# A change to a kernel

A Trainium2 kernel in raw Bass. Each change is traced through the code before it is run; then its result is given, and at the end why.

## The inputs

From the reference program:

~~~python
kernel_name = 'mk_flamingo_gated_d1_seqx_r4_d9e327'
~~~

The reference program's inputs, by name, type and shape:

~~~text
x: float32 [16, 512, 256]
ctx_512: float32 [16, 64, 128]
g_xattn: float32 [1]
g_ffn: float32 [1]
L0_xattn_Wk: float32 [256, 256]
L0_xattn_bk: float32 [256]
L0_xattn_Wq: float32 [256, 256]
L0_xattn_bq: float32 [256]
L0_xattn_Wv: float32 [256, 256]
L0_xattn_bv: float32 [256]
L0_xattn_Wck: float32 [128, 256]
L0_xattn_bck: float32 [256]
L0_xattn_Wcq: float32 [256, 256]
L0_xattn_bcq: float32 [256]
L0_xattn_Wcv: float32 [128, 256]
L0_xattn_bcv: float32 [256]
L0_xattn_Wp: float32 [256, 256]
L0_xattn_bp: float32 [256]
L0_ffn_router_w: float32 [256, 16]
L0_ffn_router_bias: float32 [16]
L0_ffn_expert_gate_w: float32 [15, 256, 128]
L0_ffn_expert_up_w: float32 [15, 256, 128]
L0_ffn_expert_down_w: float32 [15, 128, 256]
L0_ffn_conv_w: float32 [128, 256, 3]
L0_ffn_shared_up_w: float32 [256, 128]
L0_ffn_shared_down_w: float32 [128, 256]
~~~

## The kernel

This version passes the check below. Parts that the changes do not touch are left out, as marked.

~~~python
from contextlib import ExitStack
import concourse.bass as bass
from concourse import mybir
ALU = mybir.AluOpType
ACT = mybir.ActivationFunctionType
F32 = mybir.dt.float32
BF16 = mybir.dt.bfloat16
I32 = mybir.dt.int32
U32 = mybir.dt.uint32
AX = mybir.AxisListType.X
P = 128
HEAD_GROUP = 4
# ... lines 13 to 36 left out
        before = self.start(kind, 1) - self.credit
# ... lines 38 to 40 left out
ROUTE_STEPS = {(0, 5): ("stats", 0), (0, 6): ("stats", 1), (0, 7): ("stats", 2), (0, 8): ("stats", 3), (0, 10): "aggregate", (0, 14): "normalise", (0, 23): "max", (1, 0): "shift", (1, 2): "sum",
               (1, 3): "invert", (1, 4): "probs", (1, 5): "top", (1, 6): "index", (1, 7): "as float",
               (1, 8): "hot", (1, 9): "both", (1, 10): "weigh", (1, 13): "own rows", (1, 14): "at",
# ... lines 44 to 51 left out
def attention_phase(nc, x, ctx, g_xattn, W, x1s, g_ffn, router_w, router_bias, turned, rows, keep, ffn, scratch, out):
    B, T, C = x.shape
    TC, CC = ctx.shape[1:]
    H, D = 16, C // 16
    E, N = router_w.shape[1], B * T
    KC, QT = C // P, T // P
# ... lines 58 to 63 left out
    RING = 3
# ... lines 65 to 92 left out
    def scalar_units(kind):
        prev, cur, nxt = PARTS[kind]
        out = []
        for c in range(KC):
            if nxt and c == 0:
                out += [("xT", t) for t in range(QT)]
# ... lines 99 to 142 left out
    assert len(scalar_units("mid")) % RING == 0
# ... lines 144 to 153 left out
    with ExitStack() as st:
        def sb(name, shape, dt=F32):
            return st.enter_context(nc.sbuf_tensor(name, shape, dt))
        def sem(name):
            return st.enter_context(nc.semaphore(name))
        banks_s = [st.enter_context(nc.psum_tensor(f"scalar_bank{i}", [P, 512], F32)) for i in range(RING)]
        banks_v = [st.enter_context(nc.psum_tensor(f"vector_bank{i}", [P, 512], F32)) for i in range(RING)]
# ... lines 161 to 175 left out
        ident = sb("ident", [P, P])
# ... lines 177 to 204 left out
        yc = [sb(f"yc{g}", [P, QT, HEAD_GROUP, D]) for g in range(2)]
        yT = sb("yT", [P, KC, T])
        xr = sb("xr", [P, QT, C])
        xn2 = [sb(f"xn2{i}", [P, QT, ROW]) for i in range(2)]
# ... lines 209 to 211 left out
        before, ones = sb("before", [P, P], BF16), sb("ones", [P, P], BF16)
# ... lines 213 to 220 left out
        both = sb("both", [P, QT, E], BF16)
# ... lines 222 to 224 left out
        running = sb("running", [P, E])
# ... lines 226 to 234 left out
        setup_vec = sem("setup_vec")
        setup_pe = sem("setup_pe")
        gate_ready = sem("gate_ready")
        scalar_filled = sem("scalar_filled")
        scalar_drained = sem("scalar_drained")
        vector_filled = sem("vector_filled")
        vector_drained = sem("vector_drained")
        pv_filled = sem("pv_filled")
        pv_drained = sem("pv_drained")
        norm_step = sem("norm_step")
        masked = sem("masked")
        y_added = sem("y_added")
        split_done = sem("split_done")
        h_ready = sem("h_ready")
        r_ready = sem("r_ready")
        m_ready = sem("m_ready")
        msplit_done = sem("msplit_done")
        msplit_step = sem("msplit_step")
        x_in = sem("x_in")
        ctx_in = sem("ctx_in")
        xr_in = sem("xr_in")
        xres_ready = sem("xres_ready")
        stats_ready = sem("stats_ready")
        mv_ready = sem("mv_ready")
        rstd_step = sem("rstd_step")
        rstd_ready = sem("rstd_ready")
        xn_ready = sem("xn_ready")
        scr_written = sem("scr_written")
        low_ready, cols_written = sem("low_ready"), [sem(f"cols_written{i}") for i in range(2)]
        stack_in = [[sem(f"stack_in{c}{pair}") for pair in range(HU // 2)] for c in range(KC)]
        m_stored = sem("m_stored")
        m_in = [[sem(f"m_in{c}{g}") for g in range(2)] for c in range(KC)]
        x1_stored = sem("x1_stored")
        route_loaded, route_pool, route_vec = sem("route_loaded"), sem("route_pool"), sem("route_vec")
        gate2_ready, ids_ready, twin_ready = sem("gate2_ready"), sem("ids_ready"), sem("twin_ready")
        stats2_ready, mv2_ready, rstd2_step, rstd2_ready = sem("stats2"), sem("mv2"), sem("rstd2_step"), sem("rstd2")
        xn2_ready, turned_saved = sem("xn2_ready"), sem("turned_saved")
        logits_shifted, logits_exp, route_step = sem("logits_shifted"), sem("logits_exp"), sem("route_step")
        hot_ready, slot_ready, scattered = sem("hot_ready"), sem("slot_ready"), sem("scattered")
        ROUTE_LOADS = 2 + QT
        NFIRST, NW = 8, 14
        def stack_count(pair, n):
            return 16 * 7 * (n - pair % 2)
        RANKS = (VU.upto("post", B, ("rk",)) - 1) % RING
# ... lines 279 to 285 stand in the diff
        memory = dict(inputs=[flat.rearrange("p (k t) -> p k t", k=KC) for flat in (
                          xt[:, :, :].rearrange("p t c -> p (t c)"), xn[:, :, :].rearrange("p t c -> p (t c)"),
                          xnT[:, :, :].rearrange("p k t -> p (k t)"), flat_parts[:, 0:KC * T])],
                      sums=[y[:, :, :, :].rearrange("p t h d -> p t (h d)"),
                            yT[:, :, :].rearrange("p k t -> p (k t)").rearrange("p (t c) -> p t c", c=C), xr[:, :, :],
                            xT2[:, :, :].rearrange("p k t -> p (k t)").rearrange("p (t c) -> p t c", c=C)],
                      hidden=usum_all, tanh=wv[:, :, :].rearrange("p k c -> p (k c)"),
                      raw=bv[:, :, :, :].rearrange("p k t c -> p (k t c)"), conv=flat_parts[:, QT * C:],
                      dense=wq_all[:, :, :, :, :].rearrange("p n k c d -> p (n k c d)"),
                      got=[pt[g][:, :, :].rearrange("p a b -> p (a b)") for g in range(2)], ident=ident, gate=gate2,
                      banks_t=banks_s[0:2], banks_d=[pv_self, pv_cross],
                      hole_banks=[(pv_self, pv_cross), (banks_v[(RANKS + 1) % RING], banks_v[(RANKS + 2) % RING])],
                      loop_banks=[(banks_v[0], banks_v[1], banks_s[0]), (banks_v[2], banks_s[1], banks_s[2])],
                      late_rows=stack_all[:, :, :, :].rearrange("p c h a -> p (c h a)").bitcast(F32),
                      more_inputs=[flat[:, 0:KC * T].rearrange("p (k t) -> p k t", k=KC) for flat in (
                          q32, xn2[0][:, :, :].rearrange("p t c -> p (t c)"), xn2[1][:, :, :].rearrange("p t c -> p (t c)"),
                          bv[:, :, :, :].rearrange("p k t c -> p (k t c)"))],
                      half_sums=wp[:, :, :].rearrange("p k (m i) -> p m k i", m=2),
                      pair=flat_parts[:, QT * C + 3 * C:QT * C + 3 * C + T],
                      raw_gate=vcst[:, :, :, :].rearrange("p c h d -> p (c h d)"),
                      mixed=[vst[:, :, :, :, :].rearrange("p t c h d -> p (t c h d)"),
                             ct_all[:, :, :, :].rearrange("p g j t -> p (g j t)")])
        combine = CombineStage(nc, st, x1s, ffn, scratch, keep, out, experts, memory)
        block = st.enter_context(nc.Block())
        def over_batches(eng, body, skip=()):
            if "pro" not in skip:
                body("pro", 0)
            body("first", 0)
            for b in range(1, B - 1):
                body("mid", b)
            body("last", B - 1)
            body("post", B)
        @block.sync
        def _(sp):
            def load_x(b):
                sp.dma_start(xt[:, :, :], x[b].rearrange("(t p) c -> p t c", p=P)).then_inc(x_in, 16)
            def load_ctx(b):
                for i in range(2):
                    sp.dma_start(ctile[i * TC:(i + 1) * TC, :], ctx[b]).then_inc(ctx_in, 16)
            def load_xr(b):
                sp.dma_start(xr[:, :, :], x[b].rearrange("(t p) c -> p t c", p=P)).then_inc(xr_in, 16)
            def first_fills():
                rows = scr[0].rearrange("s (d h) t -> (s d) h t", h=HU)
                by_column = scr[0].rearrange("s p t -> p s t")
                def query_side(heads, done):
                    at = 0
                    for n in (3, 2, 1):
                        sp.dma_start(stack[0][at:at + n * D, heads, 0:K0], rows[0:n * D, heads, 0:K0]).then_inc(done, 16)
                        at += n * D
                def key_side(heads, done):
                    at = 0
                    for first, n in ((0, 2), (0, 2), (0, 1), (2, 1)):
                        sp.dma_start(stack[0][at:at + n * D, heads, K0:ALLC],
                                     rows[first * D:(first + n) * D, heads, K0:ALLC]).then_inc(done, 16)
                        at += n * D
# ... lines 341 to 359 left out
            def read_stack(kind, b, c, pair, width=2):
# ... lines 361 to 367 left out
                at = 0
                for n in (3, 2, 1):
                    sp.dma_start(stack[c][at:at + n * D, heads, 0:K0],
                                 rows[0:n * D, heads, 0:K0]).then_inc(stack_in[c][pair], 16)
                    at += n * D
                at = 0
                for first, n in ((0, 2), (0, 2), (0, 1), (2, 1)):
                    sp.dma_start(stack[c][at:at + n * D, heads, K0:ALLC],
                                 rows[first * D:(first + n) * D, heads, K0:ALLC]).then_inc(stack_in[c][pair], 16)
                    at += n * D
# ... lines 378 to 403 left out
            sp.wait_ge(scalar_filled, SU.upto("pro", 0, ("xT", QT - 1)))
# ... lines 405 to 474 left out
        def _(pool):
# ... lines 476 to 482 left out
            pool.memset(ident[:, :], 0.0).then_inc(setup_pool, 1)
            pool.wait_ge(setup_pool, 2)
            pool.affine_select(out=ident[:, :], in_=ident[:, :], compare_op=ALU.not_equal, fill=1.0, base=0,
# ... lines 486 to 490 left out
            pool.tensor_copy(ident_b[:, :], ident[:, :]).then_inc(setup_pool, 1)
# ... lines 492 to 529 left out
            def scatter(n, i):
# ... lines 531 to 550 left out
                pool.indirect_dma_start(
                    out=rows[:, :], out_offset=bass.IndirectOffsetOnAxis(ap=slot[:, i:i + 1], axis=0),
# ... lines 553 to 589 left out
            def add_cross(kind, b, c, g):
# ... lines 591 to 593 left out
                pool.tensor_tensor(dst, dst, yc[g][:, :, :, :], ALU.add).then_inc(y_added, 1)
# ... lines 595 to 655 left out
        def _(act):
# ... lines 657 to 661 left out
            def bank(kind, name):
                return banks_s[SU.slot(kind, name, RING)]
            def transposed(kind, b):
                for t in range(QT):
                    act.wait_ge(scalar_filled, SU.upto(kind, b, ("xT", t)))
                    ps = bank(kind, ("xT", t))
# ... lines 668 to 671 left out
            def projected(kind, b, c):
# ... lines 673 to 675 left out
                for i, cols in enumerate(COLS):
# ... lines 677 to 682 left out
                    act.activation(q32[:, cols], bank(kind, ("proj", c, i))[:, 0:cols.stop - cols.start], ACT.Identity,
# ... lines 684 to 689 left out
                    act.activation(parts[:, 0, cols], q32[:, cols], ACT.Copy).then_inc(h_ready, 1)
# ... lines 691 to 707 left out
            def next_rows(kind, b):
                act.wait_ge(xn_ready, LN.upto(kind, b, 0))
                act.dma_start(xt[:, :, :], x[min(b + 2, B - 1)].rearrange("(t p) c -> p t c", p=P)).then_inc(x_in, 16)
                if b + 2 < B:
                    act.wait_ge(scalar_filled, SU.upto(kind, b, ("xT", QT - 1)))
# ... lines 713 to 724 left out
            def exponentials(kind, b, c, k):
# ... lines 726 to 730 left out
                act.activation(dst, bank(kind, ("st", c, k))[:, :], ACT.Exp, scale=SCALE).then_inc(scalar_drained, 1)
# ... lines 732 to 779 left out
        def _(dve):
            dve.memset(one_rows[0], PAIR_OF_ONES).then_inc(stack_ones, 1)
            def weights_placed():
# ... lines 783 to 792 left out
                for rows_of in xn2:
                    dve.memset(rows_of[:, :, C:ROW], 0.0).then_inc(route_vec, 1)
            def rest_placed():
                dve.wait_ge(weights_in, 16 * NW)
                dve.wait_ge(gate_ready, 1)
                dve.tensor_scalar(wp[:, :, :], wp[:, :, :], gate[:, 0:1], None, ALU.mult).then_inc(setup_vec, 1)
                dve.tensor_scalar(bpg[:, :], bpg[:, :], gate[:, 0:1], None, ALU.mult).then_inc(y_added, 4)
# ... lines 800 to 807 left out
                dve.tensor_copy(running[:, :], keep["starts"][:, :]).then_inc(route_vec, 1)
                dve.wait_ge(route_vec, 5)
            def filled(kind, b, name):
                dve.wait_ge(vector_filled, VU.upto(kind, b, name))
                return banks_v[(VU.upto(kind, b, name) - 1) % RING]
# ... lines 813 to 827 left out
            def ln_apply(n, t):
                if t == 0:
                    dve.wait_ge(rstd_ready, n)
                last = dve.tensor_scalar(xn[:, t, :], xt[:, t, :], mv[:, t, 0:1], rstd[:, t:t + 1],
                                         ALU.subtract, ALU.mult)
# ... lines 833 to 856 left out
            def route_step_of(kind, b, what):
# ... lines 858 to 871 left out
                elif what == "normalise":
# ... lines 873 to 875 left out
                    for t in range(QT):
                        last = dve.tensor_scalar(xn2[(b - 1) % 2][:, t, 0:C], xr[:, t, :], mv2[:, t, 0:1], rstd2[:, t:t + 1],
                                                 ALU.subtract, ALU.mult)
# ... lines 879 to 903 left out
                elif what == "probs":
                    linked(b)
                    link(dve.tensor_tensor(prob[:, :, :], prob[:, :, :], z4[:, :].unsqueeze(2).to_broadcast(bc), ALU.mult))
# ... lines 907 to 933 left out
                elif what == "weigh":
                    linked(b)
                    link(dve.scalar_tensor_tensor(
                        out=keep["weight"][:, 2 * (b - 1):2 * b, :].rearrange("p k t -> p t k"), in0=top[:, :, 0:2],
                        scalar=gate2[:, 0:1], in1=s4[:, :].unsqueeze(2).to_broadcast([P, QT, 2]), op0=ALU.mult, op1=ALU.mult))
                elif what[0] == "rk":
                    ps = filled(kind, b, what)
                    for k in range(2):
                        last = dve.tensor_tensor(place[:, k, :, :], ps[:, 0:QT * E].rearrange("p (t e) -> p t e", e=E),
                                                 running[:, :].unsqueeze(1).to_broadcast(bc), ALU.add)
                    link(last)
                    linked(b)
                    dve.tensor_tensor(running[:, :], running[:, :], ps[:, QT * E:(QT + 1) * E],
# ... lines 947 to 950 left out
                elif what == "at":
                    linked(b)
                    dve.wait_ge(vector_drained, VU.upto(kind, b, ("rk",)))
                    link(dve.tensor_tensor(hot[:, :, :, :].rearrange("p k t e -> p (k t e)"),
                                           hot[:, :, :, :].rearrange("p k t e -> p (k t e)"),
                                           place[:, :, :, :].rearrange("p k t e -> p (k t e)"), ALU.mult))
# ... lines 957 to 967 left out
            def subtract_part(kind, b, c, i):
                dve.wait_ge(h_ready, 4 * SPLIT.upto(kind, b, c) - 3 + i)
# ... lines 970 to 977 left out
            def next_rows():
# ... lines 979 to 981 left out
                dve.wait_ge(scalar_filled, SU.upto("pro", 0, ("xT", QT - 1)))
                for t in range(QT):
                    ln_apply(2, t)
            def beside(kind, b, c, k):
                if PARTS[kind][1] and PARTS[kind][2]:
# ... lines 987 to 991 left out
                    if (c, k) in LN_ROWS:
                        if LN_ROWS[c, k] == 0:
                            dve.wait_ge(scalar_filled, SU.upto(kind, b, ("xT", QT - 1)))
# ... lines 995 to 1029 left out
            def normalise(kind, b, c, g, w):
                n = 2 * YADD.upto(kind, b, (c, g)) - 2 * YADD.credit - (1 if w == "x" else 0)
                h = HU * c + HEAD_GROUP * g
                dst = yc[g][:, :, :, :] if w == "x" else y[:, :, h:h + HEAD_GROUP, :]
# ... lines 1034 to 1038 left out
                dve.tensor_tensor(dst, ps[:, :, :, 0:D], recip[w][:, :, :].unsqueeze(3).to_broadcast([P, QT, HEAD_GROUP, D]),
                                  ALU.mult).then_inc(vector_drained, 1)
# ... lines 1041 to 1098 left out
        def _(pe):
            pe.wait_ge(setup_pool, 3)
            def weights_placed():
                pe.wait_ge(setup_vec, 5)
                pe.transpose(banks_v[0][:, 0:8], bias_perm[:, :], ident[0:8, 0:8]).then_inc(setup_pe, 1)
# ... lines 1104 to 1109 left out
            def claim_s(kind, b, name):
                n = SU.upto(kind, b, name) - RING
                if kind != "pro" or n > 0:
                    pe.wait_ge(scalar_drained, n)
                return banks_s[SU.slot(kind, name, RING)]
            def claim_v(kind, b, name):
                n = VU.upto(kind, b, name) - RING
                if kind != "pro" or n > 0:
                    pe.wait_ge(vector_drained, n)
                return banks_v[(VU.upto(kind, b, name) - 1) % RING]
# ... lines 1120 to 1137 left out
            def transpose_inputs(kind, b):
                pe.wait_ge(xn_ready, LN.upto(kind, b, 0))
                pe.wait_ge(ctx_in, 32 * LN.upto(kind, b, 0))
                for t in range(QT):
                    ps = claim_s(kind, b, ("xT", t))
                    if t == QT - 1:
                        pe.transpose(ps[:, KC * P:(KC + 1) * P], ctile[:, :], ident[:, :])
                    for k in range(KC):
                        last = pe.transpose(ps[:, k * P:(k + 1) * P], xn[:, t, k * P:(k + 1) * P], ident[:, :])
                    last.then_inc(scalar_filled, 1)
            def transpose_sums(kind, b, c, g, w):
                ps = claim_v(kind, b, ("tU", c, g, w))
                pe.wait_ge(pv_drained, PV.upto(kind, b, (w, c, g)) if (c, g) != (1, 1) else PV.start(kind, b) - (w == "x"))
                for t in range(QT):
                    last = pe.transpose(ps[:, t * P:(t + 1) * P], usum[w, g][:, t * P:(t + 1) * P], ident[:, :])
# ... lines 1153 to 1230 left out
            def route_unit(kind, b, name):
                ps = claim_v(kind, b, name)
                if name[0] == "rT":
                    t = name[1]
                    pe.wait_ge(xn2_ready, b)
                    for k in range(KC):
                        last = pe.transpose(ps[:, k * P:(k + 1) * P], xn2[(b - 1) % 2][:, t, k * P:(k + 1) * P], ident[:, :])
# ... lines 1238 to 1252 left out
            def transpose_output(kind, b, k):
# ... lines 1254 to 1256 left out
                for t in range(QT):
                    last = pe.transpose(ps[:, t * P:(t + 1) * P],
                                        y[:, t, HU * k:HU * (k + 1), :].rearrange("p h d -> p (h d)"), ident[:, :])
# ... lines 1260 to 1331 left out
            def body(kind, b):
                prev, cur, nxt = PARTS[kind]
                if cur:
                    value_products(kind, b, 1)
                    cross_value_products(kind, b, 1)
                if nxt:
                    transpose_inputs(kind, b)
                if prev:
                    for w in ("x", "s"):
                        transpose_sums(kind, b, 1, 1, w)
                if kind == "pro":
                    weights_placed()
                if nxt:
                    pe.wait_ge(scalar_drained, SU.upto(kind, b, ("xT", QT - 1)))
                for c in range(KC):
                    for i in range(4):
                        if nxt:
                            projections(kind, b, c, (i,))
                        if (c, i) == (1, 0) and cur and nxt:
                            transpose_sums(kind, b, 0, 0, "s")
                        if i < 3 and (cur if c == 0 else nxt) and kind != "pro":
                            for k in (2 * i, 2 * i + 1):
                                max_unit(kind, b, 1 - c, k)
                    if kind == "pro" and c == 1:
                        rest_placed()
                        for k in range(SM_PRE):
                            max_unit(kind, b, 0, k)
                    main(kind, b, c)
            over_batches(pe, body)
            pe.wait_ge(vector_drained, VU.upto("post", B, ("rk",)))
            experts.tensor_table(pe)
            combine.hole_gate(pe, 2)
            combine.hole_up(pe, 2)
            combine.hole_gate(pe, 3)
            combine.hole_up(pe, 3)
            experts.tensor(pe, combine.h_ready)
            combine.tensor(pe)
LANES = 8
ROW = 264
def expert_tiles(N, ER):
    return (2 * N + ER * (P - 1)) // P
def bucket(N):
    return N + P
def first_result(N, ER):
    return ER * bucket(N) + LANES * P
# ... lines 1377 to 1388 stand in the diff
        self.N, self.ER, self.E, self.C, self.I, self.KC, self.NT, self.NB = N, ER, ER + 1, C, I, KC, NT, NB
        self.NSTEPS = NT + self.DOWN_LAG
        self.rows = sc["rows"]
        self.SPARE = ER * bucket(N)
        E = ER + 1
        def sb(name, shape, dt=F32):
            return st.enter_context(nc.sbuf_tensor(name, shape, dt))
        def sem(name):
            return st.enter_context(nc.semaphore(name))
        def carve(region, *sizes):
            out, at = [], 0
            for n in sizes:
                out.append(memory[region][:, at:at + n])
                at += n
            return out
        self.ALLW = KC * 2 * I + C
        self.flat = memory["weights"]
# ... lines 1406 to 1416 stand in the diff
        self.ends = [sb(f"ends{i}", [P, E]) for i in range(2)]
        self.num_i, self.num = sb("num_i", [P, NB], I32), sb("num", [P, NB])
        self.ge, self.jumps = sb("ge", [P, NB, ER]), sb("jumps", [P, NB, ER])
        self.jump = sb("jump", [P, E])
        self.expert, self.offset = sb("expert", [P, NB]), sb("offset", [P, NB])
        self.place = sb("tile_place", [P, 2, NB])
        self.table, self.rows_i = sb("table", [1, NT], I32), sb("rows_i", [1, NT], I32)
        self.tails_i = sb("tails_i", [P, E], I32)
        self.NTAILS = ER + LANES
        self.tail = sb("tail", [P, ROW + self.NTAILS])
        self.spare = sb("spare", [P, NB])
        self.passed = sem("passed_expert")
        self.weights_in, self.pool_setup = sem("c_weights"), sem("c_pool")
        self.table_step, self.place_ready, self.place_turned = sem("table_step"), sem("place_ready"), sem("place_turned")
        self.table_ready, self.rows_ready = sem("table_ready"), sem("rows_ready")
        self.tails_ready, self.tails_in = sem("tails_ready"), sem("tails_in")
        self.yo_padded = sem("yo_padded")
        self.x_in = [sem(f"xg_in{r}") for r in range(self.XLANES)]
        self.xT_filled, self.xT_drained = sem("cxT_filled"), sem("cxT_drained")
        self.gu_filled, self.silu_ready, self.h_ready = sem("cgu_filled"), sem("silu_ready"), sem("ch_ready")
        self.weights_staged = sem("weights_staged")
        self.y_filled, self.y_drained = sem("cy_filled"), sem("cy_drained")
        self.y_saved = [sem(f"cy_saved{r}") for r in range(LANES)]
    def load_weights(self, sp, part):
        e = slice(*((0, 8), (8, 12), (12, self.ER))[part])
        for k in range(self.KC):
            for m, n in enumerate(("expert_gate_w", "expert_up_w")):
                sp.dma_start(self.wgu[:, e, k, m, :],
                             self.W[n][e, k * P:(k + 1) * P, :].rearrange("e p i -> p e i")).then_inc(self.weights_in, 16)
        sp.dma_start(self.wd[:, e, :], self.W["expert_down_w"][e, :, :].rearrange("e i c -> i e c")).then_inc(self.weights_in, 16)
    def write_spare(self, sp):
        for n in range(LANES):
            sp.dma_start(self.rows[self.SPARE + n * P:self.SPARE + (n + 1) * P, :],
                         self.tail[:, self.ER + n:self.ER + n + ROW]).then_inc(self.tails_in, 16)
    def write_tails(self, sp, experts):
        sp.wait_ge(self.tails_ready, 1)
        for e in experts:
            row = sp.value_load(self.tails_i[0:1, e:e + 1], min_val=0, max_val=self.SPARE - P)
            sp.dma_start(self.rows[bass.ds(row, P), :], self.tail[:, e:e + ROW]).then_inc(self.tails_in, 16)
    def row_of(self, sp, i):
        return sp.value_load(self.rows_i[0:1, i:i + 1], min_val=0, max_val=self.SPARE + (LANES - 1) * P)
    def sync_table(self, sp):
        sp.wait_ge(self.rows_ready, 1)
        self.first_row = self.row_of(sp, 0)
    def sync(self, sp, between):
        sp.wait_ge(self.tails_in, 16 * self.NTAILS)
        for i in range(self.NT):
            r, k = i % self.XLANES, i // self.XLANES
            if k > 0:
                j = i - self.XLANES
                sp.wait_ge(self.y_saved[j % LANES], 16 * (j // LANES + 1))
            row = self.first_row if i == 0 else self.row_of(sp, i)
            sp.dma_start(self.xg[r], self.rows[bass.ds(row, P), :]).then_inc(self.x_in[r], 16)
            between(sp, i)
    def gpsimd_setup(self, pool):
        pool.iota(self.num_i[:, :], pattern=[[P, self.NB]], base=0, channel_multiplier=1).then_inc(self.pool_setup, 1)
        pool.iota(self.jump[:, :], pattern=[[0, self.E]], base=bucket(self.N), channel_multiplier=0,
                  allow_small_or_imprecise_dtypes=True).then_inc(self.pool_setup, 1)
    def gpsimd(self, pool, between):
        for i in range(self.NT):
            between(pool, i)
            r = i % self.XLANES
            pool.wait_ge(self.x_in[r], 16 * (i // self.XLANES + 1))
            pool.wait_ge(self.y_drained, i + 1)
            pool.sem_inc(self.passed, 1)
            pool.indirect_dma_start(
                out=self.rows[:, :],
# ... lines 1484 to 1504 stand in the diff
        n = [0]
        def link(ins):
            n[0] += 1
            ins.then_inc(self.table_step, 1)
            dve.wait_ge(self.table_step, n[0])
        E, ER, NB, NT = self.E, self.ER, self.NB, self.NT
        running, starts = self.memory["running"][:, :], self.keep["starts"][:, :]
        tiles, tiles_i, ends, num, jump = self.tiles, self.tiles_i, self.ends, self.num, self.jump
        ge, jumps, expert, offset, place = self.ge, self.jumps, self.expert, self.offset, self.place
        dve.wait_ge(self.pool_setup, 2)
        dve.tensor_copy(num[:, :], self.num_i[:, :])
        link(dve.tensor_scalar(tiles_i[:, 0:NB], self.num_i[:, :], LANES - 1, None, ALU.bitwise_and))
        dve.tensor_scalar(self.spare[:, :], tiles_i[:, 0:NB], float(P), float(self.SPARE), ALU.mult, ALU.add)
        link(dve.tensor_tensor(tiles[:, :], running, starts, ALU.subtract))
        link(dve.tensor_scalar(tiles[:, :], tiles[:, :], float(P - 1), None, ALU.add))
        link(dve.tensor_copy(tiles_i[:, :], tiles[:, :]))
        link(dve.tensor_scalar(tiles_i[:, :], tiles_i[:, :], 7, None, ALU.logical_shift_right))
        link(dve.tensor_copy(tiles[:, :], tiles_i[:, :]))
        link(dve.tensor_copy(ends[0][:, :], tiles[:, :]))
        src = 0
        for d in (1, 2, 4, 8):
            dve.tensor_copy(ends[1 - src][:, 0:d], ends[src][:, 0:d])
            link(dve.tensor_tensor(ends[1 - src][:, d:E], ends[src][:, d:E], ends[src][:, 0:E - d], ALU.add))
            src = 1 - src
        assert src == 0
        link(dve.scalar_tensor_tensor(out=jump[:, :], in0=tiles[:, :], scalar=-float(P), in1=jump[:, :], op0=ALU.mult, op1=ALU.add))
        dve.tensor_scalar(jump[:, ER - 1:ER], jump[:, ER - 1:ER], float(LANES * P), None, ALU.add)
        bc = [P, NB, ER]
        link(dve.tensor_tensor(ge[:, :, :], num[:, :].unsqueeze(2).to_broadcast(bc),
                               ends[0][:, 0:ER].unsqueeze(1).to_broadcast(bc), ALU.is_ge))
        dve.tensor_reduce(expert[:, :], ge[:, :, :], axis=AX, op=ALU.add)
        link(dve.tensor_tensor(jumps[:, :, :], ge[:, :, :], jump[:, 0:ER].unsqueeze(1).to_broadcast(bc), ALU.mult))
        dve.tensor_scalar(expert[:, :], expert[:, :], float(ER - 1), None, ALU.min)
        link(dve.tensor_reduce(offset[:, :], jumps[:, :, :], axis=AX, op=ALU.add))
        dve.tensor_scalar(place[:, 1, :], expert[:, :], float(self.ALLW), None, ALU.mult)
        link(dve.scalar_tensor_tensor(out=offset[:, :], in0=num[:, :], scalar=float(P), in1=offset[:, :],
                                      op0=ALU.mult, op1=ALU.add))
        dve.tensor_tensor(place[:, 0, :], offset[:, :], self.spare[:, :], ALU.min).then_inc(self.place_ready, 1)
    def vector_turned(self, dve):
        NB, NT, turned = self.NB, self.NT, self.memory["bank_table"]
        dve.wait_ge(self.place_turned, 1)
        dve.tensor_copy(self.rows_i[:, :], turned[0:1, 0:NT]).then_inc(self.rows_ready, 1)
# ... lines 1547 to 1555 stand in the diff
            last = dve.memset(yo[:, self.C:ROW], 0.0)
        last.then_inc(self.yo_padded, 1)
        dve.wait_ge(self.weights_in, 16 * 15)
# ... lines 1559 to 1581 stand in the diff
        for q in range(2):
            for t in range(NB):
# ... lines 1584 to 1591 stand in the diff
        def down_rows(i):
            return pe.value_load(self.table[0:1, i:i + 1], min_val=0, max_val=(self.ER - 1) * self.ALLW)
# ... lines 1594 to 1617 stand in the diff
            if 0 <= i < NT:
# ... lines 1619 to 1625 stand in the diff
class CombineStage:
    AHEAD = 4
    BY_POOL = 2
    def __init__(self, nc, st, x1s, W, sc, keep, out, experts, memory):
        B, T, C = out.shape
        QT, KC = T // P, C // P
        I = W["shared_up_w"].shape[1]
        TAPS = W["conv_w"].shape[2]
        PAD = TAPS - 1
        assert TAPS == 3 and T % 2 == 0
        self.x1s, self.W, self.keep, self.out, self.experts = x1s, W, keep, out, experts
        self.rows_turned = sc["turned"]
        R0 = first_result(B * T, experts.ER)
        self.results = sc["rows"][R0:R0 + 2 * B * T, :].rearrange("(b p m) w -> b p m w", p=P, m=2 * QT)
        self.B, self.T, self.C, self.QT, self.KC, self.I, self.TAPS, self.PAD = B, T, C, QT, KC, I, TAPS, PAD
        def sem(name):
            return st.enter_context(nc.semaphore(name))
        self.psT, self.psD = memory["banks_t"], memory["banks_d"]
        self.hole_banks, self.loop_banks = memory["hole_banks"], memory["loop_banks"]
        rows = memory["late_rows"]
        self.at = memory["sums"] + [rows[:, i * QT * C:(i + 1) * QT * C].rearrange("p (t c) -> p t c", c=C) for i in range(B - 4)]
        self.xT = [(memory["inputs"] + memory["inputs"] + memory["more_inputs"] + memory["inputs"])[n] for n in range(B)]
        at = (B - 4) * QT * C
        self.th, self.h = memory["tanh"], [memory["hidden"][:, i, :] for i in range(self.AHEAD)] + [rows[:, at:at + T]]
        self.conv_raw = memory["raw"][:, 0:C * TAPS].rearrange("p (c a) -> p c a", a=TAPS)
        self.conv = memory["conv"][:, 0:KC * TAPS * I].rearrange("p (k a i) -> p k a i", k=KC, a=TAPS)
        dense, at = memory["dense"], KC * I + C
        self.up = dense[:, 0:KC * I].rearrange("p (k i) -> p k i", k=KC)
        self.down = dense[:, KC * I:at]
        self.minus = dense[:, at:at + KC * I].rearrange("p (k i) -> p k i", k=KC)
        self.half_sums = memory["half_sums"]
        self.spread = dense[:, at + KC * I:at + KC * I + T].rearrange("p (e u) -> p e u", e=2)
        self.raw_gate, self.pair = memory["raw_gate"], memory["pair"]
        self.mixed_rows = [m.rearrange("p (q k t) -> p q k t", q=2, k=KC) for m in memory["mixed"]]
        self.got = [memory["got"][i // 2][:, i % 2 * 2 * QT * C:(i % 2 + 1) * 2 * QT * C]
                    .rearrange("p (m t c) -> p m t c", m=2, t=QT) for i in range(4)]
        self.ident, self.gate = memory["ident"], memory["gate"]
        self.loaded, self.conv_ready = sem("d_loaded"), sem("d_conv_ready")
        self.pe_setup = sem("d_pe_setup")
        self.x1_in = [sem(f"d_x1_in{i}") for i in range(4)]
        self.xT_in = [sem(f"d_xT_in{i}") for i in range(4)]
        self.got_in = [sem(f"got_in{i}") for i in range(4)]
        self.saved = [sem(f"d_saved{i}") for i in range(4)]
        self.g_filled, self.u_filled, self.tanh_ready = sem("d_g"), sem("d_u"), sem("tanh_ready")
        self.silu_ready, self.h_ready = sem("silu_gate"), sem("d_h_ready")
# ... lines 1671 to 1682 left out
    def load_xT(self, sp, n):
        sp.dma_start(self.xT[n].rearrange("p k t -> p (k t)"), self.rows_turned[n]).then_inc(self.xT_in[n % 4], 16)
    def load_x1(self, sp, b):
        sp.dma_start(self.at[b], self.x1s[b].rearrange("(p t) c -> p t c", t=self.QT)).then_inc(self.x1_in[b % 4], 16)
# ... lines 1687 to 1700 left out
    def sync(self, sp):
        B, NT = self.B, self.experts.NT
        for r in range(LANES):
            sp.wait_ge(self.experts.y_saved[r], 16 * ((NT - r + LANES - 1) // LANES))
        for b in range(4):
            self.load_got(sp, b)
        for b in range(B):
# ... lines 1708 to 1717 left out
            if b < B - 1:
                sp.wait_ge(self.down_added, self.ADDED0 + 2 * b + 2)
                sp.dma_start(out, self.at[b]).then_inc(self.saved[b % 4], 16)
            for i in range(2 if b == B - 1 else 0):
                sp.wait_ge(self.down_added, self.ADDED0 + 2 * b + i + 1)
                sp.dma_start(out[:, 2 * i:2 * i + 2, :], self.at[b][:, 2 * i:2 * i + 2, :]).then_inc(self.saved[b % 4], 16)
        for r in range(4):
            sp.wait_ge(self.saved[r], 16 * (B // 4 + (r == (B - 1) % 4)))
    def scalar_setup(self, act):
        act.wait_ge(self.pe_setup, 1)
        for k in range(self.KC):
            act.activation(self.conv[:, k, :, :].rearrange("p a i -> p (a i)"), self.psT[k][:, 0:self.TAPS * self.I],
# ... lines 1730 to 1736 left out
    def tanh(self, act, n):
        if n >= 1:
            act.wait_ge(self.silu_ready, n)
# ... lines 1740 to 1759 left out
    def scalar(self, act):
        AHEAD, B = self.AHEAD, self.B
# ... lines 1762 to 1767 left out
    def gpsimd_setup(self, pool):
        sums, minus, conv = self.half_sums, self.minus, self.conv
        pool.wait_ge(self.conv_ready, self.KC)
        pool.tensor_scalar(minus, conv[:, :, 0, :], -1.0, None, ALU.mult)
# ... lines 1772 to 1777 left out
        pool.tensor_scalar(sums[:, :, :, :], sums[:, :, :, :], 0.5, None, ALU.mult).then_inc(self.conv_step, 1)
    MIX_STEPS = 5
    def mix(self, pool, n, step):
        T, x, m = self.T, self.xT[n], self.mixed_rows[n % 2]
# ... lines 1782 to 1800 left out
    def gpsimd(self, pool):
# ... lines 1802 to 1804 left out
        for k in range(self.BY_POOL):
# ... lines 1806 to 1808 left out
            for m in range(2):
                pool.tensor_tensor(self.at[b][:, :, :], self.at[b][:, :, :], self.got[b % 4][:, m, :, :],
# ... lines 1811 to 1824 left out
    def gated(self, dve, n, gate, psU):
        h = self.h[n % len(self.h)]
        dve.wait_ge(self.tanh_ready, n + 1)
        dve.scalar_tensor_tensor(out=h, in0=self.th, scalar=1.0, in1=gate,
                                 op0=ALU.add, op1=ALU.mult).then_inc(self.silu_ready, 1)
        dve.wait_ge(self.silu_ready, n + 1)
        dve.wait_ge(self.u_filled, n + 1)
        dve.tensor_tensor(h, h, psU[:, :], ALU.mult).then_inc(self.h_ready, 1)
    def scale_down(self, dve):
        dve.wait_ge(self.loaded, 16 * self.NL)
        dve.tensor_scalar(self.down, self.down, self.gate[:, 0:1], 0.5, ALU.mult, ALU.mult).then_inc(self.down_added, self.ADDED0)
    def vector_hole(self, dve, n):
        psG, psU = self.hole_banks[n % 2]
        self.gated(dve, n, psG[:, :], psU)
    def vector(self, dve):
        B, AHEAD = self.B, self.AHEAD
        def terms(b, added=False):
# ... lines 1842 to 1845 left out
            for m in range(2):
                dve.tensor_tensor(self.at[b][:, :, :], self.at[b][:, :, :], self.got[b % 4][:, m, :, :],
                                  ALU.add).then_inc(self.term_added, 1)
                dve.wait_ge(self.term_added, 2 * b + m + 1)
        def last_product(b):
# ... lines 1851 to 1853 left out
            for i in range(2):
                dve.wait_ge(self.down_filled, 2 * b + i + 1)
                d = self.at[b][:, 2 * i:2 * i + 2, :].rearrange("p t c -> p (t c)")
                dve.tensor_tensor(d, self.psD[i][:, :], d, ALU.add).then_inc(self.down_added, 1)
        def gated(n):
            self.gated(dve, n, self.raw_gate, self.loop_banks[n % 2][2])
        between = {0: (), 1: (0,), 2: (1,), 3: (2, 3)}
        for b in range(B - AHEAD):
# ... lines 1862 to 1865 left out
            gated(n)
# ... lines 1867 to 1871 left out
    def conv_turned(self, pe):
        pe.wait_ge(self.loaded, 16 * self.NL)
        for k in range(self.KC):
            for a in range(self.TAPS):
                last = pe.transpose(self.psT[k][:, a * self.I:(a + 1) * self.I],
                                    self.conv_raw[:, k * P:(k + 1) * P, a], self.ident[:, :])
        last.then_inc(self.pe_setup, 1)
    def hole_gate(self, pe, n):
        KC, TAPS, T, PAD, xT, psG = self.KC, self.TAPS, self.T, self.PAD, self.xT[n], self.hole_banks[n % 2][0]
        if n >= 2:
            pe.wait_ge(self.h_ready, n - 1)
        pe.wait_ge(self.xT_in[n % 4], self.landed(n))
        for a in reversed(range(TAPS)):
            late = PAD - a
            for k in range(KC):
                last = pe.matmul(psG[:, late:], self.conv[:, k, a, :], xT[:, k, 0:T - late], start=(a == TAPS - 1 and k == 0),
                                 stop=(a == 0 and k == KC - 1), skip_group_check=True)
        last.then_inc(self.g_filled, 1)
    def up_products(self, pe, n, psU):
        KC, xT = self.KC, self.xT[n]
        for k in range(KC):
            last = pe.matmul(psU[:, :], self.up[:, k, :], xT[:, k, :], start=(k == 0), stop=(k == KC - 1))
# ... lines 1894 to 1898 left out
        KC, half = self.KC, self.T // 2
# ... lines 1900 to 1910 left out
    def tensor(self, pe):
        B, C, NT, AHEAD = self.B, self.C, self.experts.NT, self.AHEAD
        def down(b):
            pe.wait_ge(self.h_ready, b + 1)
# ... lines 1915 to 1920 left out
        pe.wait_ge(self.experts.xT_drained, NT)
        pe.wait_ge(self.experts.h_ready, NT)
        pe.wait_ge(self.experts.y_drained, NT)
        pe.wait_ge(self.conv_step, 4)
        for b in range(B - AHEAD):
            n = b + AHEAD
            pe.wait_ge(self.h_ready, n - 1)
# ... lines 1928 to 1933 left out
def flamingo_gated_block(nc, x, ctx_512, g_xattn, g_ffn, Wk, bk, Wq, bq, Wv, bv, Wck, bck, Wcq, bcq, Wcv, bcv, Wp, bp,
                         router_w, router_bias, expert_gate_w, expert_up_w, expert_down_w, conv_w, shared_up_w,
                         shared_down_w, out):
    B, T, C = x.shape
    N, QT, E = B * T, T // P, router_w.shape[1]
# ... lines 1939 to 1945 left out
    scratch = dict(
        turned=dram("turned_rows", (B, P, C // P * T)),
        rows=dram("rows", (first_unused(N, E - 1) + (E - 1 + LANES) * P, ROW)))
    with ExitStack() as st:
        keep = dict(weight=st.enter_context(nc.sbuf_tensor("keep_weight", [P, B * 2, QT], F32)),
# ... lines 1951 to 1975 left out
~~~

## The check

Each version is built for the chip and then run in the instruction-level simulator with its race detector on. The run must end, and the outputs must be finite and agree with the reference within bounds. A version can fail by a data race, a semaphore race, a deadlock, NaN or inf, wrong values, a read of memory that it has not written, or a refusal by the build. The simulator fills memory that was never written with NaN and refuses most reads of bytes that still belong to an earlier tile.

## Change 1, to the kernel above

~~~diff
--- before.py
+++ after.py
@@ -279,7 +279,8 @@
         memory = dict(weights=stack_all[:, :, :, :].rearrange("p c h a -> p (c h a)").bitcast(F32),
                       gathered=pt[0][:, :, :].rearrange("p a b -> p (a b)"),
                       computed=pt[1][:, :, :].rearrange("p a b -> p (a b)"),
-                      ident=ident, running=running, banks_x=banks_s[0:2], bank_table=banks_s[2],
+                      ident=ident, running=running, banks_x=banks_s, bank_table=banks_s[2],
+                      gated=[flat[:, i * P:(i + 1) * P] for flat in (yc[g][:, :, :, :].rearrange("p t h d -> p (t h d)") for g in range(2)) for i in range(2)],
                       banks_gu=[banks_v[(RANKS + n) % RING] for n in range(RING)], banks_y=[pv_self, pv_cross])
         experts = ExpertStage(nc, st, ffn, scratch, keep, N, memory)
         flat_parts = parts[:, :, :].rearrange("p s t -> p (s t)").bitcast(F32)
@@ -1377,12 +1378,12 @@
 def first_unused(N, ER):
     return first_result(N, ER) + 2 * N
 class ExpertStage:
-    RING = 3
     XLANES = 12
-    GU_LAG, DOWN_LAG = 2, 4
+    GU_LAG, DOWN_LAG = 3, 6
+    TURNED, STAGED, GATED, HIDDEN = 5, 5, 4, 5
     def __init__(self, nc, st, W, sc, keep, N, memory):
         ER, C, I = W["expert_gate_w"].shape
-        KC, RING = C // P, self.RING
+        KC = C // P
         NT = expert_tiles(N, ER)
         NB = (NT + P - 1) // P
         self.W, self.memory, self.keep = W, memory, keep
@@ -1406,11 +1407,13 @@
         weights = self.flat[:, 0:ER * self.ALLW].rearrange("p (e w) -> p e w", e=ER)
         self.wgu = weights[:, :, 0:KC * 2 * I].rearrange("p e (k m i) -> p e k m i", k=KC, m=2)
         self.wd = weights[:, :, KC * 2 * I:]
-        views = carve("gathered", *([ROW] * self.XLANES + [KC * P] * RING + [P] * (2 * RING)))
+        views = carve("gathered", *([ROW] * self.XLANES + [KC * P] * self.TURNED + [P] * self.HIDDEN))
         self.xg, views = views[:self.XLANES], views[self.XLANES:]
-        self.xT = [v.rearrange("p (k t) -> p k t", k=KC) for v in views[:RING]]
-        self.sg, self.hT = views[RING:2 * RING], views[2 * RING:]
-        views = carve("computed", *([ROW] * LANES + [KC * 2 * I] * RING))
+        self.xT = [v.rearrange("p (k t) -> p k t", k=KC) for v in views[:self.TURNED]]
+        self.hT = views[self.TURNED:]
+        self.sg = memory["gated"]
+        self.psX, self.psGU, self.psY = ([bank[:, 0:C] for bank in memory[n]] for n in ("banks_x", "banks_gu", "banks_y"))
+        views = carve("computed", *([ROW] * LANES + [KC * 2 * I] * self.STAGED))
         self.yo, views = views[:LANES], views[LANES:]
         self.staged = [v.rearrange("p (k m i) -> p k m i", k=KC, m=2) for v in views]
         self.tiles, self.tiles_i = sb("tiles", [P, E]), sb("tiles_i", [P, E], I32)
@@ -1484,21 +1487,20 @@
                 out_offset=bass.IndirectOffsetOnAxis(ap=self.xg[r][:, self.C:self.C + 1].bitcast(U32), axis=0),
                 in_=self.yo[i % LANES], in_offset=None).then_inc(self.y_saved[i % LANES], 16)
     def scalar(self, act):
-        RING, NT, GU_LAG = self.RING, self.NT, self.GU_LAG
-        psX, psGU = self.memory["banks_x"], self.memory["banks_gu"]
+        NT, GU_LAG = self.NT, self.GU_LAG
         for j in range(NT + GU_LAG):
             if j < NT:
                 act.wait_ge(self.xT_filled, j + 1)
-                if j >= RING:
-                    act.wait_ge(self.gu_filled, j - RING + 1)
-                act.activation(self.xT[j % RING].rearrange("p k t -> p (k t)"), psX[j % 2][:, 0:self.C],
+                if j >= self.TURNED:
+                    act.wait_ge(self.gu_filled, j - self.TURNED + 1)
+                act.activation(self.xT[j % self.TURNED].rearrange("p k t -> p (k t)"), self.psX[j % 3],
                                ACT.Copy).then_inc(self.xT_drained, 1)
             i = j - GU_LAG
             if 0 <= i < NT:
                 act.wait_ge(self.gu_filled, i + 1)
-                if i >= RING:
-                    act.wait_ge(self.h_ready, i - RING + 1)
-                act.activation(self.sg[i % RING], psGU[i % RING][:, 0:P], ACT.Silu).then_inc(self.silu_ready, 1)
+                if i >= self.GATED:
+                    act.wait_ge(self.h_ready, i - self.GATED + 1)
+                act.activation(self.sg[i % self.GATED], self.psGU[i % 3][:, 0:P], ACT.Silu).then_inc(self.silu_ready, 1)
     def vector_tails(self, dve):
         dve.tensor_copy(self.tails_i[:, :], self.memory["running"][:, :]).then_inc(self.tails_ready, 1)
     def vector_table(self, dve):
@@ -1547,9 +1549,9 @@
         dve.tensor_copy(self.table[:, :], turned[0:1, NB * P:NB * P + NT]).then_inc(self.table_ready, 1)
     def stage(self, dve, i):
         at = dve.value_load(self.table[0:1, i:i + 1], min_val=0, max_val=(self.ER - 1) * self.ALLW)
-        if i >= self.RING:
-            dve.wait_ge(self.gu_filled, i - self.RING + 1)
-        dve.tensor_copy(self.staged[i % self.RING].rearrange("p k m i -> p (k m i)"),
+        if i >= self.STAGED:
+            dve.wait_ge(self.gu_filled, i - self.STAGED + 1)
+        dve.tensor_copy(self.staged[i % self.STAGED].rearrange("p k m i -> p (k m i)"),
                         self.flat[:, bass.ds(at, self.KC * 2 * self.I)]).then_inc(self.weights_staged, 1)
     def vector_first(self, dve):
         for yo in self.yo:
@@ -1559,23 +1561,23 @@
         dve.wait_ge(self.table_ready, 1)
         self.stage(dve, 0)
     def vector(self, dve):
-        RING, NT, GU_LAG, DOWN_LAG = self.RING, self.NT, self.GU_LAG, self.DOWN_LAG
-        psGU, psY = self.memory["banks_gu"], self.memory["banks_y"]
+        NT, GU_LAG, DOWN_LAG, HIDDEN = self.NT, self.GU_LAG, self.DOWN_LAG, self.HIDDEN
         for j in range(self.NSTEPS):
             if 0 < j < NT:
                 self.stage(dve, j)
-            i = j - GU_LAG
-            if 0 <= i < NT:
-                dve.wait_ge(self.silu_ready, i + 1)
-                if i >= RING:
-                    dve.wait_ge(self.y_filled, i - RING + 1)
-                dve.tensor_tensor(self.hT[i % RING], self.sg[i % RING], psGU[i % RING][:, P:2 * P], ALU.mult).then_inc(self.h_ready, 1)
             i = j - DOWN_LAG
             if 0 <= i < NT:
                 dve.wait_ge(self.y_filled, i + 1)
                 if i >= LANES:
                     dve.wait_ge(self.y_saved[i % LANES], 16 * (i // LANES))
-                dve.tensor_copy(self.yo[i % LANES][:, 0:self.C], psY[i % 2][:, 0:self.C]).then_inc(self.y_drained, 1)
+                dve.tensor_copy(self.yo[i % LANES][:, 0:self.C], self.psY[i % 2]).then_inc(self.y_drained, 1)
+            i = j - GU_LAG
+            if 0 <= i < NT:
+                dve.wait_ge(self.silu_ready, i + 1)
+                if i >= HIDDEN:
+                    dve.wait_ge(self.y_filled, i - HIDDEN + 1)
+                dve.tensor_tensor(self.hT[i % HIDDEN], self.sg[i % self.GATED], self.psGU[i % 3][:, P:2 * P],
+                                  ALU.mult).then_inc(self.h_ready, 1)
     def tensor_table(self, pe):
         NB, ident, turned = self.NB, self.memory["ident"], self.memory["bank_table"]
         pe.wait_ge(self.place_ready, 1)
@@ -1584,8 +1586,8 @@
                 last = pe.transpose(turned[0:1, (q * NB + t) * P:(q * NB + t + 1) * P], self.place[:, q, t:t + 1], ident[:, :])
         last.then_inc(self.place_turned, 1)
     def tensor(self, pe, hidden_ready):
-        RING, NT, KC, C = self.RING, self.NT, self.KC, self.C
-        psX, psGU, psY = self.memory["banks_x"], self.memory["banks_gu"], self.memory["banks_y"]
+        NT, KC, C = self.NT, self.KC, self.C
+        psX, psGU, psY = self.psX, self.psGU, self.psY
         ident, flat = self.memory["ident"], self.flat
         pe.wait_ge(self.weights_in, 16 * 15)
         pe.wait_ge(self.table_ready, 1)
@@ -1594,24 +1596,24 @@
         at = down_rows(0)
         for j in range(self.NSTEPS):
             if j < NT:
-                if j >= 2:
-                    pe.wait_ge(self.xT_drained, j - 1)
+                if j >= 3:
+                    pe.wait_ge(self.xT_drained, j - 2)
                 pe.wait_ge(self.x_in[j % self.XLANES], 16 * (j // self.XLANES + 1))
                 for c in range(KC):
-                    last = pe.transpose(psX[j % 2][:, c * P:(c + 1) * P], self.xg[j % self.XLANES][:, c * P:(c + 1) * P], ident[:, :])
+                    last = pe.transpose(psX[j % 3][:, c * P:(c + 1) * P], self.xg[j % self.XLANES][:, c * P:(c + 1) * P], ident[:, :])
                 last.then_inc(self.xT_filled, 1)
             i = j - self.GU_LAG
             if 0 <= i < NT:
-                q = i % RING
+                q = i % 3
                 pe.wait_ge(self.xT_drained, i + 1)
                 if i == 1:
                     pe.wait_ge(hidden_ready, 4)
-                if i >= RING:
-                    pe.wait_ge(self.h_ready, i - RING + 1)
+                if i >= 3:
+                    pe.wait_ge(self.h_ready, i - 2)
                 pe.wait_ge(self.weights_staged, i + 1)
                 for m in range(2):
                     for c in range(KC):
-                        last = pe.matmul(psGU[q][:, m * P:(m + 1) * P], self.staged[q][:, c, m, :], self.xT[q][:, c, :],
+                        last = pe.matmul(psGU[q][:, m * P:(m + 1) * P], self.staged[i % self.STAGED][:, c, m, :], self.xT[i % self.TURNED][:, c, :],
                                          start=(c == 0), stop=(c == KC - 1))
                 last.then_inc(self.gu_filled, 1)
             i = j - self.DOWN_LAG
@@ -1619,7 +1621,7 @@
                 pe.wait_ge(self.h_ready, i + 1)
                 if i >= 2:
                     pe.wait_ge(self.y_drained, i - 1)
-                pe.matmul(psY[i % 2][:, 0:C], self.hT[i % RING], flat[:, bass.ds(at + KC * 2 * self.I, C)], start=True,
+                pe.matmul(psY[i % 2], self.hT[i % self.HIDDEN], flat[:, bass.ds(at + KC * 2 * self.I, C)], start=True,
                           stop=True).then_inc(self.y_filled, 1)
                 if i + 1 < NT:
                     at = down_rows(i + 1)
~~~

### Trace

1. Hunks in order.
 - Memory dict: `banks_x` grows from `banks_s[0:2]` to all three banks; `bank_table` stays `banks_s[2]`. A new `gated` entry gives four views of `yc[0]` and `yc[1]`.
 - Class constants: `RING` goes, `GU_LAG, DOWN_LAG` go from 2, 4 to 3, 6, and the depths become `TURNED, STAGED, GATED, HIDDEN = 5, 5, 4, 5`.
 - `__init__`: new carves of `pt[0]` (xg, xT, hT) and `pt[1]` (yo, staged). `sg` moves to `yc`, and `psX`, `psGU`, `psY` become `[:, 0:C]` slices.
 - `scalar`: xT on 5 slots, psX on 3 banks, sg on 4 slots; semaphores `gu_filled`, `h_ready`.
 - `stage`: 5 slots. `vector`: the y copy now stands before the h product; hT has 5 slots.
 - `tensor`: psX on 3 banks with `xT_drained`, psGU on 3 with `h_ready`, and new slot indices for staged, xT and hT.

2. Shapes. `ROW = 264` and C = 256 fit `[:, C:ROW]` of eight pad columns and KC = 2 (`W` rows per `k * P`). D = C // 16 = 16. The four-chunk output (`2 * i:2 * i + 2`, i < 2) fixes QT = 4. So `yc[g]` holds 4·4·16 = 256 floats, exactly two views of P = 128. The flattening `p t h d -> p (t h d)` covers a whole contiguous tensor. Four views match `GATED = 4`.

3. Carve sizes. `gathered`: 12·264 + 5·256 + 5·128 = 3168 + 1280 + 640 = 5088 floats, against 4704 before. `computed`: with I = P, 8·264 + 5·512 = 2112 + 2560 = 4672, against 3648. Does `pt[g]` hold 5088? Its allocation is left out. The old carve proves at least 4704 for pt[0], if pt[0] and pt[1] are alike. A causal group of four heads would take 4·(512 + 384 + 256 + 128) = 5120, which would hold 5088, but that size is an inference. This stays open with no sign of an overflow.

4. Who else uses `yc`? DVE writes it in `normalise` with `dst = yc[g][...] if w == "x"`; GpSimd reads it in `add_cross`, `pool.tensor_tensor(dst, dst, yc[g][...]).then_inc(y_added, 1)`. None of the printed CombineStage regions names it. Can silu 0 on ACT overwrite `yc[0]` before that read? The silu waits `gu_filled >= 1`, a PE matmul far behind `transpose_output` of y. The wait of that transpose on `y_added` is in left-out lines 1254-1256. The data itself demands it: x1, the routing table and `place_ready` all follow from the summed y. The read therefore precedes `table_ready`, which PE waits on in `tensor` before any transpose or matmul. The overlap question closes there.

5. `banks_s[2]` as table and as psX[2]. PE transposes places into it; DVE copies `turned[0:1, 0:NT]` with `rows_ready` and then the table half with `table_ready`. PE writes psX[2] at j = 2 with no drain wait. Are both DVE reads finished? The table copy is covered by `pe.wait_ge(self.table_ready, 1)`. The rows copy is covered again by `x_in`: sync waits `rows_ready >= 1` before loading any xg, and PE waits `x_in[2] >= 16`. Both reads are ordered, so there is no bank conflict. Banks 0 and 1 keep their old first trips. The conv setup uses only `psT` = banks 0 and 1. The combine loop later takes bank 2 behind `xT_drained >= NT`.

6. PSUM reuse.
 - psX: at j = 3 PE waits `xT_drained >= 1`, so tile 0 is out. In general `j - 2` proves tile j-3 drained, which is right for three banks.
 - psGU: at i = 3 `h_ready >= 1`, at i = 10 `h_ready >= 8`, so tile 7 was read by DVE, which read after silu. Right. The ACT and DVE reads of one bank are ordered by `silu_ready`.
 - psY: i = 2 waits `y_drained >= 1`. Unchanged.
 - The hole stages share banks_v and the pv banks. `i == 1` still waits `hidden_ready >= 4`, now at j = 4; the first down product is at j = 6, later in PE order. The gu 0 bank is RANKS, not a hole bank.

7. SBUF slot reuse, each with the needed count.
 - xT: j = 5 waits `gu_filled >= 1`; tile 0 was consumed. j = 10 waits 6, so tile 5 was consumed.
 - staged: i = 5 waits `gu_filled >= 1`. PE reads `i % 5`, DVE writes `i % 5`.
 - sg: i = 4 waits `h_ready >= 1`. Writer and reader both use `i % 4`.
 - hT: i = 5 waits `y_filled >= 1`; reader and writer use `i % 5`.
 - yo: `y_saved[i % 8] >= 16 * (i // 8)`, unchanged; one lane, one save in flight.
 Every constant agrees with its depth.

8. First use of the new slots in `pt`. xT[3], xT[4] and hT are written after `xT_filled` or `silu_ready`, which follow later PE instructions than the attention products that read pt. The Trainium skill's TensorE page says MATMULs start and complete in program order, so those reads are over. `staged[3]` and `[4]` are written by DVE after its own table copies, which waited `place_turned` from PE, behind the same products. Nothing reads a new slot before its writer: PE waits `weights_staged >= i + 1`, `xT_drained >= i + 1` and `h_ready >= i + 1`.

9. Does the longer pipeline deadlock? In step j, PE needs ACT's xT j-3 (step j-3), DVE's stage j-3 (step j-3), h j-6 (step j-3) and y j-8 (step j-2). ACT needs PE step j (transpose j, gu j-3), gu j-5 and h j-7. DVE needs gu j-5, y_filled j-6 from PE step j, then silu j-3 from ACT step j. The order inside a step is PE, ACT, DVE, with no edge back. The swapped order in `vector` only puts y j-6, available in PE step j, before h j-3; h waits on y_filled of j-8. No cycle.
 First trips: j = 3 gives gu 0, silu 0, h 0; j = 6 gives down 0 and y 0. Last: PE and DVE run to j = NT + 5, down NT-1; ACT runs to NT + 2, silu NT-1. All NT counts are met.

10. Loads and saves. Sync load i waits for the save of i-12; PE step j needs load j, while y j-12 is drained at DVE step j-6. The margin shrinks but stays positive, and xg is not overwritten early because the save of a tile comes after its transpose. The `between` callbacks on SP and GpSimd are left out. A wait in them on `passed` nearer than six tiles behind the load could close a cycle with the new lag; no printed line shows one.

11. Operands and names. No printed `RING` use of the class remains. `ps[:, 0:C]` is 256 columns, so `psGU[q][:, P:2 * P]` and `psX[..][:, c * P:(c + 1) * P]` stay inside. ACT and DVE read PSUM, PE writes it, and sg is SBUF fp32. The DVE product takes one PSUM input only, as the Trainium skill's PSUM page requires.

12. After all tiles, `got` overwrites pt behind every `y_saved`, each of which follows the y copy and so all earlier reads of xT, hT and staged. No race.

13. Weighing. No fault was found in the printed lines. The riskiest new access is PE's write to `banks_s[2]` at j = 2, closed by `pe.wait_ge(self.table_ready, 1)` together with `x_in`. The remaining doubt is the unseen size of `pt` and the unseen `between` waits. A pass is the forecast.

Verdict before the run: it passes the check (chance of passing: 86 in 100).

### Result

The version passed the check. It also gave the right result on a Trainium2 chip.

## Why change 1 passed

A near version failed with a data race:

~~~text
PsumBankConflict: PSUM bank conflict (core 0): Activation READ(scalar_bank0) and the earlier PE WRITE(scalar_bank0) both use PSUM bank 0, partitions 0-31, and nothing orders them: the earlier instruction is PE instruction #7395 and engine Activation is only synchronized with PE instructions through #7389.
Prior Instruction I-31768 :  PE Matmult out=[dt.float32@scalar_bank0_set+384:[[512, 128], [1, 128]]] in=[dt.float32@ident_set:[[128, 128], [1, 128]], dt.float32@pt0_set+920:[[5120, 128], [1, 128]]] start_tensor_calc=True stop_tensor_calc=True is_transpose=True tile_size=(128, 128) tile_position=(0, 0)  update:S[cxT_filled]++1
[cut]
~~~

From that version to this one (the hunks that bear on the fault; 4 others are left out):

~~~diff
--- before.py
+++ after.py
@@ -1413,7 +1413,5 @@
         self.hT = views[self.TURNED:]
         self.sg = memory["gated"]
-        self.psX = [memory["banks_x"][i % 3][:, i // 3 * C:(i // 3 + 1) * C] for i in range(6)]
-        self.psGU = [memory["banks_gu"][i % 3][:, i // 3 * C:(i // 3 + 1) * C] for i in range(6)]
-        self.psY = [memory["banks_y"][i % 2][:, i // 2 * C:(i // 2 + 1) * C] for i in range(4)]
+        self.psX, self.psGU, self.psY = ([bank[:, 0:C] for bank in memory[n]] for n in ("banks_x", "banks_gu", "banks_y"))
         views = carve("computed", *([ROW] * LANES + [KC * 2 * I] * self.STAGED))
         self.yo, views = views[:LANES], views[LANES:]
@@ -1496,5 +1494,5 @@
                 if j >= self.TURNED:
                     act.wait_ge(self.gu_filled, j - self.TURNED + 1)
-                act.activation(self.xT[j % self.TURNED].rearrange("p k t -> p (k t)"), self.psX[j % 6],
+                act.activation(self.xT[j % self.TURNED].rearrange("p k t -> p (k t)"), self.psX[j % 3],
                                ACT.Copy).then_inc(self.xT_drained, 1)
             i = j - GU_LAG
@@ -1599,18 +1597,18 @@
         for j in range(self.NSTEPS):
             if j < NT:
-                if j >= 6:
-                    pe.wait_ge(self.xT_drained, j - 5)
+                if j >= 3:
+                    pe.wait_ge(self.xT_drained, j - 2)
                 pe.wait_ge(self.x_in[j % self.XLANES], 16 * (j // self.XLANES + 1))
                 for c in range(KC):
-                    last = pe.transpose(psX[j % 6][:, c * P:(c + 1) * P], self.xg[j % self.XLANES][:, c * P:(c + 1) * P], ident[:, :])
+                    last = pe.transpose(psX[j % 3][:, c * P:(c + 1) * P], self.xg[j % self.XLANES][:, c * P:(c + 1) * P], ident[:, :])
                 last.then_inc(self.xT_filled, 1)
             i = j - self.GU_LAG
             if 0 <= i < NT:
-                q = i % 6
+                q = i % 3
                 pe.wait_ge(self.xT_drained, i + 1)
                 if i == 1:
                     pe.wait_ge(hidden_ready, 4)
-                if i >= 6:
-                    pe.wait_ge(self.h_ready, i - 5)
+                if i >= 3:
+                    pe.wait_ge(self.h_ready, i - 2)
                 pe.wait_ge(self.weights_staged, i + 1)
                 for m in range(2):
~~~

The change could most easily have broken in the reuse of the PSUM banks by the longer pipeline. Here each tile owns a whole bank: `psX[j % 3]` is `[:, 0:C]` of one bank. Before tile j's transposes PE runs `pe.wait_ge(self.xT_drained, j - 2)`, which proves that ACT has finished tile j-3, the last user of that bank.

The near version put two tiles side by side in a bank, with `banks_x"][i % 3][:, i // 3 * C:(i // 3 + 1) * C]`, and waited only from `j >= 6`, on `j - 5`. Its message names a PE transpose writing `scalar_bank0_set+384` from `pt0_set+920`, with `update:S[cxT_filled]`. Column 384 is 256 + 128, the upper half at c = 1. Offset 920 is 3·264 + 128, so the slot is xg 3 and the tile is likely 3. The ACT read is then likely tile 0's copy out of columns 0 to 255. Nothing ordered them: ACT was synchronized with PE only through #7389, and the write is #7395.

The columns are disjoint, yet the Trainium skill's PSUM page says that two engines in one bank and quadrant collide even so. The message enforces the same by bank and partitions. The near version on a chip: not run.

The trace in hindsight. Step 6 decided it: "`j - 2` proves tile j-3 drained, which is right for three banks", and tile 7 for psGU at i = 10, both correct on a recount. 

Step 3's open size is settled by the message: the row step of `pt0_set` is 5120, which holds 5088 and matches the inferred sum. For `pt[1]`, needing 4672, the pass settles it.

Step 4 rested on left-out lines 1254-1256 and on data flow for the `y_added` wait. Step 10 left the `between` callbacks open. The pass shows no race and no cycle from either. Step 13 ranked the write to `banks_s[2]` at j = 2 as riskiest, while the near version failed on bank reuse, which step 6 had closed.

To carry over. When a pipeline over PSUM is made deeper, check that each drain wait counts back to the last tile in the same bank and quadrant, since disjoint columns of one bank do not separate two engines.
